# A change to a kernel

A Trainium2 kernel in raw Bass. Each change is traced through the code before it is run; then its result is given, and at the end why.

## The inputs

The reference program's inputs, by name, type and shape:

~~~text
x: float32 [4, 256, 256]
fside_BxS2xS2_0: float32 [4, 256, 256]
ctx_1024: float32 [4, 256, 128]
L0_attn_w_kv_a: float32 [256, 320]
L0_attn_q_a_gamma: float32 [192]
L0_attn_w_qb: float32 [192, 3072]
L0_attn_kv_a_gamma: float32 [64]
L0_attn_w_kvb: float32 [64, 4096]
L0_attn_w_o: float32 [2048, 256]
L0_ffn_router_w: float32 [32, 256]
L0_ffn_e_bias: float32 [32]
L0_ffn_W_gate: float32 [32, 256, 128]
L0_ffn_W_up: float32 [32, 256, 128]
L0_ffn_W_down: float32 [32, 128, 256]
L0_ffn_shared_gate: float32 [256, 256]
L0_ffn_shared_up: float32 [256, 256]
L0_ffn_shared_down: float32 [256, 256]
~~~

## The kernel

This version passes the check below. Parts that the changes do not touch are left out, as marked.

~~~python
from contextlib import ExitStack
import concourse.bass as bass
from concourse import mybir
ALU = mybir.AluOpType
ACT = mybir.ActivationFunctionType
AX = mybir.AxisListType
F32 = mybir.dt.float32
BF16 = mybir.dt.bfloat16
U32 = mybir.dt.uint32
P = 128
B, S, D = 4, 256, 256
NT = B * S // P
NJ = S // P
KD = D // P
NH, DN, DR, DV, QL, KL = 16, 128, 64, 128, 192, 64
DQK = KL + DR
HC = 4
GH = 4
NHU = B * NH
E, TOPK, NG, TKG = 32, 4, 8, 3
# ... lines 21 to 24 left out
XG = 4
NG_E = E // XG
XR = 64
NPAIR = E // 2
# ... lines 29 to 32 left out
FINISH = ("combine", 0), ("mix", 5), ("combine", 1), ("mix", 6), ("combine", 2), ("combine", 3), ("mix", 7), (
# ... lines 34 to 39 stand in the diff
NOSLOT = 4096.0
# ... lines 41 to 47 left out
NLATE = NPAIR + len(MIXED) * P
# ... lines 49 to 55 left out
    ("r_choose", 1), ("r_weights", 2), ("r_pos", 4), ("r_slots", 1)) + tuple((f"scatter{i}", 4) for i in range(NJ * TOPK))
# ... lines 57 to 63 stand in the diff
    ("x_scale", ("s_gate", 0)), ("x_scale", ("s_up", 0)), ("x_scale", ("r_weights", 2)),
# ... lines 65 to 71 left out
SCATTER_AFTER = ("x_qscale", "x_round", "x_qT", "x_mm", "x_smooth2", "x_scale2", "x_back2", "x_qscale2")
# ... lines 73 to 92 stand in the diff
            at += FRONT_NEXT
    units = [(NJ * b + j, c) for b in range(B) for c in range(NH // HC) for j in range(NJ)]
    ahead = 3
    def late(kind, b):
        return ("scatter", b, int(kind[7:])) if kind.startswith("scatter") else (kind, b)
    for b in range(B):
# ... lines 99 to 101 left out
        at = 4 * NH * (b + 1) + Y_AT
# ... lines 103 to 109 left out
        for kind, gap in CROSS_AND_ROUTE:
            at += gap if b < B - 2 else min(gap, 3)
# ... lines 112 to 120 stand in the diff
        for what in ODD_SLOT if hn % 2 else EVEN_SLOT:
# ... lines 122 to 146 left out
    for kind, _ in CROSS_AND_ROUTE:
# ... lines 148 to 169 left out
    steps += [("gather", t) for t in range(NT) if t not in MIXED]
    steps += FINISH
# ... lines 172 to 180 stand in the diff
    "s_gate": [("sg", 1)], "s_up": [("su", 1)], "s_down": [("sd", 1)],
    "xpT": [("xpT", 1)], "gate_up": [("gu", 1)], "hidT": [("hidT", 1)], "down": [("dn", 1)],
    "mix": [("mix", 1)],
}
class Ring:
    def __init__(self, steps):
        self.at = {}
# ... lines 188 to 190 left out
        for step in steps:
# ... lines 192 to 196 left out
            for name, empties in ITEMS.get(step[0], []):
# ... lines 198 to 201 left out
                    n += 1
# ... lines 203 to 210 stand in the diff
    y_dram = nc.dram_tensor("expert_out", (E * XR, D), F32, kind="Internal").ap()
    with ExitStack() as stack:
        def sb(name, shape, dt=F32):
            return stack.enter_context(nc.sbuf_tensor(name, shape, dt))
        def sem(name):
            return stack.enter_context(nc.semaphore(name))
# ... lines 217 to 219 left out
        cst = sb("consts", [P, NCONST])
        id_bf = sb("ident_bf16", [P, P], BF16)
        tri_bf = sb("tri_bf16", [P, P], BF16)
        ones_bf = sb("ones_bf16", [P, P], BF16)
# ... lines 224 to 235 stand in the diff
        reg_b = sb("region_b", [P, 8192])
# ... lines 237 to 248 stand in the diff
        kT = reg_h[:, 1024:2048].rearrange("p (b m) -> p b m", b=B)
        qn0 = reg_h[:, 2048:3072].rearrange("p (t m) -> p t m", t=NT)
        qn1 = reg_h[:, 3072:4096].rearrange("p (t m) -> p t m", t=NT)
# ... lines 252 to 255 left out
        def home(e):
            s = e % NHOME
            if s < SLOTS_A:
                r, o = reg_a, s * WE
            elif s < SLOTS_A + SLOTS_B:
                r, o = reg_b, (s - SLOTS_A) * WE
            else:
                r, o = reg_c, (s - SLOTS_A - SLOTS_B) * WE
            return r[:, o:o + WE]
        def gate_up_of(e):
            return home(e)[:, 0:2 * KD * I].rearrange("p (k m) -> p k m", k=KD)
        def down_of(e):
            return home(e)[:, 2 * KD * I:WE]
        reg_t = sb("region_t", [P, 3072])
        reg_r = sb("region_r", [P, 2048])
        wkva = reg_b[:, 6144:6784].rearrange("p (k n) -> p k n", k=KD)
# ... lines 272 to 276 left out
        hE = reg_r[:, 0:512].rearrange("p (u q) -> p u q", u=2)
# ... lines 278 to 284 stand in the diff
        qa = reg_r[:, 0:1024].rearrange("p (i d) -> p i d", i=4)
        gu = reg_r[:, 1024:2048].rearrange("p (i d) -> p i d", i=4)
        late = reg_r[:, 1024:1024 + NLATE]
        meta = reg_r[:, 1024 + NLATE:1024 + NLATE + 9 * NPAIR].rearrange("p (i m) -> p i m", i=NPAIR)
# ... lines 289 to 295 stand in the diff
        kr = sb("k_rope_tmp", [P, 2, DR])
        qs = sb("q_chunk", [P, 2, HC * DQK])
# ... lines 298 to 302 left out
        mv = sb("mean_var", [P, 3, NT, 2])
# ... lines 304 to 311 stand in the diff
        sm = sb("smooth", [P, B, 36])
        qb = sb("q_bf16", [P, 4, D], BF16)
# ... lines 314 to 316 left out
        h3T = sb("h_moeT", [P, B, KD, S])
# ... lines 318 to 325 left out
        chosen = sb("chosen", [P, NT, E], BF16)
        slotf = sb("slot_f32", [P, 4, NJ * TOPK])
# ... lines 328 to 339 stand in the diff
        bank_emptied = [sem(f"bank_emptied{k}") for k in range(NBANK)]
# ... lines 341 to 347 left out
        sg = {n: sem(n) for n in names}
        scattered = [sem(f"scattered{b}") for b in range(B)]
        y_stored = [sem(f"y_stored{g}") for g in range(NG_E)]
        gathered = [sem(f"gathered{i}") for i in range(8)]
# ... lines 352 to 354 left out
        ident = c_(C_ID, P)
        masks = c_(C_MASK, 2 * P)
        def bank(item):
            return psum[:, ring.at[item][0], :]
        def wait_empty(eng, item):
            k, before, _, _ = ring.at[item]
            if before:
                eng.wait_ge(bank_emptied[k], before)
        def wait_filled(eng, item):
            k, _, filled, _ = ring.at[item]
            eng.wait_ge(bank_filled[k], filled)
        def wait_emptied(eng, item):
            k, _, _, after = ring.at[item]
            eng.wait_ge(bank_emptied[k], after)
        def fills(ins, item):
            ins.then_inc(bank_filled[ring.at[item][0]], 1)
        def empties(ins, item):
            ins.then_inc(bank_emptied[ring.at[item][0]], 1)
        step_no = {}
        for step in steps:
# ... lines 375 to 379 left out
        q_order = [step for step in steps if step[0] == "qT"]
# ... lines 381 to 417 stand in the diff
            for i in range(NZ):
                sp.dma_start(xz[:, n * i:n * (i + 1)], zeros[:, 0:n]).then_inc(sg["xp_zeroed"], 16)
            for p in range(NH // 2):
                wait_emptied(sp, ("prepM", p))
            for e in range(SLOTS_A + 5):
                load_expert(e)
            wait_filled(sp, ("fused", NT - 1))
# ... lines 425 to 432 left out
            wait_emptied(sp, ("h2", B - 1))
            sp.wait_ge(sg["meta_zeroed"], 1)
            sp.dma_start(late, consts[:, NCONST:NCONST + NLATE]).then_inc(ld["late"], 16)
# ... lines 436 to 442 left out
            for side in range(2):
                sp.dma_start(meta[side * XR:side * XR + CAP], slots[side, :, :, W_TOK:]).then_inc(ld["meta"], 16)
# ... lines 445 to 449 left out
            for e in range(NHOME, E):
                if (e - NHOME) % XG == 0:
                    wait_filled(sp, ("dn", (e - NHOME) // XG))
# ... lines 453 to 458 left out
            for i, (_, t) in enumerate(FINISH):
                sp.wait_ge(sg["combined"], i + 1)
                sp.dma_start(ov[:, t, :], xres[:, t, :]).then_inc(sg["out_stored"], 16)
            sp.wait_ge(sg["out_stored"], 16 * NT)
        @block.tensor
        def _(pe):
            def mm(out_, lhsT, rhs, first=True, last=True):
                return nc.tensor.matmul(out_, lhsT, rhs, start=first, stop=last)
# ... lines 467 to 470 left out
            def turn(out_, in_, idn=None):
                return nc.tensor.transpose(out_, in_, ident if idn is None else idn)
            def bf(item):
                return bank(item).bitcast(BF16)
            for step in steps:
                kind, a = step[0], step[1:]
                if kind == "setup":
                    pe.wait_ge(ld["consts"], 16)
                elif kind == "hT":
                    t, = a
                    pe.wait_ge(sg["h_ready"], nth("ln1_stats", t // NJ) + 1)
# ... lines 482 to 485 left out
                elif kind == "fused":
                    t, = a
                    if t == 0:
                        pe.wait_ge(ld["wkva"], 16)
# ... lines 490 to 495 left out
                elif kind == "latT":
                    t, = a
                    pe.wait_ge(sg["lat_ready"], t + 1)
                    wait_empty(pe, step)
# ... lines 500 to 538 stand in the diff
                    wait_empty(pe, step)
                    for i in range(HC):
# ... lines 541 to 545 left out
                elif kind == "scores":
                    hn, = a
                    b, n = hn // NH, hn % NH
                    if n == 0:
                        for j in range(NJ):
                            wait_emptied(pe, ("latT", NJ * b + j))
                    if n % HC == 0:
                        for j in range(NJ):
                            wait_emptied(pe, ("qT", NJ * b + j, n // HC))
# ... lines 555 to 559 left out
                    mm(o[:, P:3 * P], q[:, P:2 * P], kT[:, b, :]).then_inc(sg["scores_ready"], 1)
# ... lines 561 to 586 left out
                elif kind in ("y_first", "y_last"):
# ... lines 588 to 594 left out
                    for i in range(n) if kind == "y_first" else range(n, NH // 2):
                        last = mm(bank(item)[:, 0:D], oT[:, (t // NJ) % 2, i, (t % 2) * P:(t % 2 + 1) * P],
# ... lines 597 to 635 stand in the diff
                    pe.wait_ge(sg["h_ready"], nth("x_stats", b) + 1)
# ... lines 637 to 642 left out
                elif kind == "x_back":
                    b, = a
                    for item, src in ((("xs", b), xsT), (("ws", b), wsT)):
                        if item[0] == "xs":
                            wait_emptied(pe, ("xT", b))
                        else:
                            pe.wait_ge(sg["scaledT_w"], b + 1)
# ... lines 650 to 719 left out
                elif kind == "r_T":
# ... lines 721 to 728 left out
                    fills(last, item)
# ... lines 730 to 736 stand in the diff
                        for k in range(KD):
                            last = mm_halves(bank(item)[:, j * E:(j + 1) * E], h3T[:, b, k, j * P:(j + 1) * P],
                                      rwT[:, k, :], k == 0, k == KD - 1)
                    fills(last, item)
                elif kind == "r_pos":
# ... lines 742 to 751 left out
                    fills(last, item)
                elif kind in ("s_gate", "s_up"):
# ... lines 754 to 760 stand in the diff
                        for k in range(KD):
                            last = mm(bank(item)[:, oh_ * 256:(oh_ + 1) * 256],
                                      shT[:, i, k, oh_ * P:(oh_ + 1) * P], h3T[:, b, k, :], k == 0, k == KD - 1)
                    fills(last, item)
# ... lines 765 to 771 stand in the diff
                        for k in range(2):
                            last = mm(bank(item)[:, j * 256:(j + 1) * 256], act_s[:, b % 2, k, j * P:(j + 1) * P],
                                      shT[:, 2, k, :], k == 0, k == 1)
                    fills(last, item)
                elif kind == "xpT":
# ... lines 777 to 783 left out
                    fills(last, step)
                elif kind == "gate_up":
                    g, = a
                    item = ("gu", g)
                    pe.wait_ge(ld_experts[g], 16 * 3 * XG)
                    for i in range((g * XG * CAP) // 256, min(-(-((g + 1) * XG * CAP + XR - CAP) // 256), NS // 2)):
                        wait_emptied(pe, ("xpT", i))
                    if g == 0:
                        pe.wait_ge(sg["padding_ready"], 1)
# ... lines 793 to 831 left out
        def _(act):
            def copy(out_, in_, scale=1.0):
                return nc.scalar.activation(out_, in_, ACT.Copy, scale=scale)
            for step in steps:
# ... lines 836 to 854 left out
                elif kind == "latT":
                    t, = a
                    wait_filled(act, step)
# ... lines 858 to 869 stand in the diff
                    wait_filled(act, step)
                    if u >= 2:
# ... lines 872 to 878 stand in the diff
                    wait_filled(act, step)
                    C = (NH // HC) * b + c
                    if C >= 2:
                        act.wait_ge(sg["scores_ready"], HC * (C - 1))
# ... lines 883 to 892 left out
                elif kind == "probsT" and a[0] % 2 != PT_DVE:
# ... lines 894 to 897 left out
                    copy(probsT[:, hn % 4, :], ps_pt[:, 0:384]).then_inc(sg["probsT_copied"], 1)
                elif kind == "pv" and a[0] % 2 == 1:
# ... lines 900 to 905 left out
                    if b == 1 and i0 == 0:
# ... lines 907 to 928 stand in the diff
# ... lines 929 to 958 left out
                elif kind == "x_scale2":
# ... lines 960 to 962 left out
                    copy(xsT[:, 0:256], gu[:, 3, :], sm[:, b, 22:23]).then_inc(sg["scaledT_a"], 1)
# ... lines 964 to 1025 left out
        def _(dve):
            v = nc.vector
            chain = [0]
            def link(ins):
                chain[0] += 1
                ins.then_inc(sg["dve_chain"], 1)
                dve.wait_ge(sg["dve_chain"], chain[0])
# ... lines 1033 to 1045 left out
            for step in steps:
# ... lines 1047 to 1050 left out
                elif kind == "ln1_stats":
                    b, = a
                    dve.wait_ge(ld[f"x{b}"], 16)
                    ln_stats(0, b)
                elif kind == "ln1_norm":
# ... lines 1056 to 1060 left out
                    if b == 0:
                        dve.wait_ge(ld["consts"], 16)
                        v.tensor_copy(id_bf[:], ident)
                        v.tensor_copy(tri_bf[:], c_(C_TRI, P)).then_inc(sg["consts_ready"], 1)
# ... lines 1065 to 1078 stand in the diff
                    kp = fused_s[:, QL + KL:QL + KL + DR]
                    o = (t % NJ) * DR
                    v.tensor_tensor(kr[:, 0, :], kp, c_(C_COS + o, DR), ALU.mult)
                    link(v.tensor_tensor(kr[:, 1, :].rearrange("p (two x) -> p two x", two=2)[:, ::-1, :],
# ... lines 1083 to 1101 stand in the diff
                    u = nth(*step)
# ... lines 1103 to 1112 left out
                    v.tensor_tensor(qp, qp,
                                    c_(C_COS + o, DR).rearrange("p (o x) -> p o x", o=1).broadcast_to([P, HC, DR]),
                                    ALU.mult).then_inc(sg["rope_parts"], 1)
# ... lines 1116 to 1141 left out
                elif kind == "y_add":
# ... lines 1143 to 1146 left out
                    if t == NT - 1:
# ... lines 1148 to 1158 stand in the diff
                    b, = a
# ... lines 1160 to 1167 left out
                elif kind == "x_T":
# ... lines 1169 to 1171 left out
                    link(v.tensor_reduce(sm[:, b, 0:2], bank(item).rearrange("p (k t) -> p k t", k=KD), AX.X, ALU.max,
                                         apply_absolute_value=True))
                    v.scalar_tensor_tensor(sm[:, b, 2:4], sm[:, b, 0:2], EPS_Q, rden[:, b, 0:2], ALU.max, ALU.mult
                                           ).then_inc(sg["ratio_ready"], 1)
                elif kind == "x_smooth":
                    b, = a
# ... lines 1178 to 1188 stand in the diff
                    b, = a
                    for i, item in enumerate((("xs", b), ("ws", b))):
                        wait_filled(dve, item)
                        last = v.tensor_reduce(sm[:, b, 10 + 2 * i:12 + 2 * i],
                                               bank(item).rearrange("p (j d) -> p j d", j=2), AX.X, ALU.max,
                                               apply_absolute_value=True)
                    link(last)
                    link(v.tensor_scalar(sm[:, b, 10:14], sm[:, b, 10:14], EPS_Q, 1.0 / QMAX, ALU.max, ALU.mult))
                    v.reciprocal(sm[:, b, 14:18], sm[:, b, 10:14]).then_inc(sg["inv_ready"], 1)
                elif kind == "x_round":
# ... lines 1199 to 1204 left out
                    v.tensor_scalar(qb[:], qa, ROUND, ROUND, ALU.add, ALU.subtract).then_inc(sg["q_ready"], 1)
# ... lines 1206 to 1214 left out
                elif kind == "x_gate":
# ... lines 1216 to 1220 left out
                    v.scalar_tensor_tensor(sm[:, b, 19:20], sm[:, b, 18:19], EPS_Q, rden[:, b, 2:3], ALU.max,
                                           ALU.mult).then_inc(sg["ratio2_ready"], 1)
                elif kind == "x_smooth2":
                    b, = a
                    dve.wait_ge(sg["smooth_root2"], b + 1)
# ... lines 1226 to 1232 stand in the diff
                    item = ("as", b)
                    wait_filled(dve, item)
                    link(v.tensor_reduce(sm[:, b, 23:27], bank(item).rearrange("p (i m) -> p i m", i=4), AX.X, ALU.max,
                                         apply_absolute_value=True))
                    link(v.tensor_scalar(sm[:, b, 23:27], sm[:, b, 23:27], EPS_Q, 1.0 / QMAX, ALU.max, ALU.mult))
                    v.reciprocal(sm[:, b, 27:31], sm[:, b, 23:27]).then_inc(sg["inv2_ready"], 1)
                elif kind == "x_round2":
# ... lines 1240 to 1245 left out
                    v.tensor_scalar(fb, fa, ROUND, ROUND, ALU.add, ALU.subtract).then_inc(sg["q2_ready"], 1)
                elif kind == "x_mm2":
# ... lines 1248 to 1258 left out
                    if b == B - 1:
                        v.memset(meta, 0.0).then_inc(sg["meta_zeroed"], 1)
# ... lines 1261 to 1263 left out
                elif kind == "r_norm":
                    b, = a
                    if b >= 2:
                        dve.wait_ge(scattered[b - 2], 16 * NJ * TOPK)
                        wait_filled(dve, ("h3T", b - 2))
                    ln_normalise(2, b, nth("r_stats", b), lambda j: h3[:, b % 2, j, 0:D])
# ... lines 1270 to 1282 stand in the diff
                    lo = rt[:, 1, 0:2 * n2].rearrange("p (g two) -> p g two", two=2)
# ... lines 1284 to 1381 left out
                    empties(v.scalar_tensor_tensor(es[:, 1, :], es[:, 0, :], 1.0, bank(("sg", b)),
                                                   ALU.add, ALU.mult), ("sg", b))
# ... lines 1384 to 1436 left out
                elif kind == "combine":
# ... lines 1438 to 1441 left out
                    for k in range(TOPK):
                        n = (t % 2) * TOPK + k
                        dve.wait_ge(gathered[n], 16 * (t // 2 + 1))
                        ins = v.scalar_tensor_tensor(xres[:, t, :], gbuf[:, n, :], wtok[:, t, k:k + 1],
# ... lines 1446 to 1450 left out
        def _(pool):
            g = nc.gpsimd
            chain = [0]
            def link(ins):
                chain[0] += 1
                ins.then_inc(sg["pool_chain"], 1)
                pool.wait_ge(sg["pool_chain"], chain[0])
            for step in steps:
# ... lines 1459 to 1513 left out
                elif kind == "gather":
                    t, = a
                    if t == 0:
                        pool.wait_ge(sg["gather_ready"], B)
# ... lines 1518 to 1521 left out
                    for k in range(TOPK):
                        n = (t % 2) * TOPK + k
                        g.indirect_dma_start(
                            out=gbuf[:, n, :], out_offset=None, in_=y_dram,
                            in_offset=bass.IndirectOffsetOnAxis(ap=gath[:, t, k:k + 1], axis=0),
                            bounds_check=E * XR - 1, oob_is_err=False).then_inc(gathered[n], 16)
def shape_constants():
    import numpy as np
    c = np.zeros((P, NCONST + NLATE), np.float32)
    i = np.arange(P)
    c[:, C_ID:C_ID + P] = np.eye(P)
    c[:, C_MASK + P:C_MASK + 2 * P] = np.where(i[None, :] > i[:, None], -1e30, 0.0)
    c[:, C_TRI:C_TRI + P] = i[:, None] < i[None, :]
    freq = (1.0 / np.float32(10000.0) ** (np.arange(0, DR, 2, dtype=np.float32) / np.float32(DR))).astype(np.float32)
    for j in range(NJ):
        angle = (np.arange(P, dtype=np.float32) + np.float32(j * P))[:, None] * freq[None, :]
        cos, sin = np.cos(angle).astype(np.float32), np.sin(angle).astype(np.float32)
        o = j * DR
        c[:, C_COS + o:C_COS + o + DR] = np.concatenate([cos, cos], 1)
        c[:, C_SIN + o:C_SIN + o + DR] = np.concatenate([sin, -sin], 1)
    c[:, C_I32:C_I32 + E] = np.arange(E)
    c[:, C_I8:C_I8 + NG] = np.arange(NG)
    c[:, C_SLOT0:C_SLOT0 + E] = np.arange(E) * CAP
    c[:, C_TOKEN:C_TOKEN + NT] = np.arange(NT)[None, :] * P + i[:, None]
# ... lines 1546 to 1554 stand in the diff
    from concourse import mybir as _mybir
# ... lines 1556 to 1563 stand in the diff
    args.append(nc.dram_tensor("out_0_dram", (B, S, D), F32, kind="ExternalOutput").ap())
# ... lines 1565 to 1567 left out
~~~

## The check

Each version is built for the chip and then run in the instruction-level simulator with its race detector on. The run must end, and the outputs must be finite and agree with the reference within bounds. A version can fail by a data race, a semaphore race, a deadlock, NaN or inf, wrong values, a read of memory that it has not written, or a refusal by the build. The simulator fills memory that was never written with NaN and refuses most reads of bytes that still belong to an earlier tile.

## Change 1, to the kernel above

~~~diff
--- before.py
+++ after.py
@@ -34,6 +34,8 @@
     "combine", 4)
 I = 128
 WE = 2 * KD * I + D
+NVEC = QL + KL + E
+NFOLD = QL + 2 * KL + D
 SM_SCALE = 1.0 / float(DN + DR) ** 0.5
 EPS_LN, EPS_RMS, EPS_Q, QMAX = 1e-5, 1e-6, 1e-6, 127.0
 ROUND = 12582912.0
@@ -57,7 +59,7 @@
 EVEN_SLOT = ("scores", 0, "norm", 1, "q", "probsT", 2, "qT", 3)
 ODD_SLOT = ("norm", "scores", "rope", 0, "probsT", 1, "pv", 2, 3)
 Y_AT, WX_AT, WX_FIRST = 19, 55, 11
-PREP_AT = (5, 12)
+PREP_AT = (4, 0), (5, 3), (6, 10), (7, 13)
 FRONT_AT, FRONT_GAPS, FRONT_NEXT = (6, 36, 50), (0, 2, 5, 8), 4
 FILL = (
     ("x_stats", ("r_groups", 2)), ("x_norm", ("r_best", 2)), ("x_T", ("r_choose", 2)),
@@ -73,20 +75,14 @@
 def plan():
     places = [[] for _ in range(4 * NHU + 200)]
     steps = [("setup",), ("ln1_stats", 0), ("ln1_norm", 0), ("hT", 0), ("hT", 1), ("fused", 0), ("fused", 1),
-             ("prepT", 0), ("latents", 0), ("prepT", 1), ("latents", 1), ("latT", 0), ("prepM", 0),
-             ("prepT", 2), ("latT", 1), ("prepT", 3), ("prepM", 1), ("prepT", 4), ("prepT", 5), ("q", 0, 0),
-             ("rope", 0, 0), ("q", 1, 0), ("prepM", 2), ("rope", 1, 0), ("prepT", 6), ("prepT", 7), ("qT", 0, 0),
-             ("prepM", 3), ("prepT", 8), ("ln1_stats", 1), ("prepT", 9), ("qT", 1, 0), ("q", 0, 1), ("ln1_norm", 1),
-             ("prepM", 4), ("prepT", 10), ("rope", 0, 1), ("prepT", 11)]
-    places[0] += [("prepM", 5)]
-    for p, at in zip((6, 7), PREP_AT):
-        places[at].append(("prepT", 2 * p))
-        places[at + 1].append(("prepT", 2 * p + 1))
-        places[at + 3].append(("prepM", p))
+             ("latents", 0), ("latents", 1), ("prepM", 0), ("latT", 0), ("prepM", 1), ("latT", 1),
+             ("q", 0, 0), ("rope", 0, 0), ("q", 1, 0), ("rope", 1, 0), ("prepM", 2), ("prepM", 3),
+             ("qT", 0, 0), ("qT", 1, 0), ("q", 0, 1), ("rope", 0, 1)]
+    for p, at in PREP_AT:
+        places[at].append(("prepM", p))
     for b, at in zip((1, 2, 3), FRONT_AT):
-        if b > 1:
-            places[at - 4].append(("ln1_stats", b))
-            places[at - 2].append(("ln1_norm", b))
+        places[at - 4].append(("ln1_stats", b))
+        places[at - 2].append(("ln1_norm", b))
         for t in (2 * b, 2 * b + 1):
             for kind, gap in zip(("hT", "fused", "latents", "latT"), FRONT_GAPS):
                 places[at + gap].append((kind, t))
@@ -112,9 +108,6 @@
             if b == B - 2 and kind.startswith("scatter"):
                 break
             places[at].append(late(kind, b))
-    places[4 * 5 + 1].append(("rwT",))
-    for i in range(3):
-        places[4 * (6 + i) + 1].append(("shT", i))
     steps += [("attention",)]
     for hn in range(NHU):
         u = hn // 2 + ahead
@@ -172,9 +165,8 @@
     return steps
 ITEMS = {
     "hT": [("hT", 1)], "fused": [("fused", 1)], "latT": [("latT", 1)],
-    "prepT": [("prepT", 1)], "prepM": [("prepM", 1)],
+    "prepM": [("prepM", 1)],
     "q": [("q", 1)], "qT": [("qT", 1)], "y_first": [("y", 1)],
-    "wx": [("fsT", 1), ("cxT", 1)], "rwT": [("rwT", 1)], "shT": [("shT", 1)],
     "x_T": [("xT", 1)], "x_back": [("xs", 1), ("ws", 1)], "x_qT": [("xqT", 1), ("xb", 1)],
     "x_mm": [("h1", 1)], "x_back2": [("as", 1)], "x_qT2": [("aqT", 1), ("wb", 1)], "x_mm2": [("h2", 1)],
     "r_T": [("h3T", 1)], "r_logit": [("logit", 1)], "r_pos": [("pos", 1)],
@@ -203,8 +195,7 @@
                 self.at[(name,) + step[1:]] = (k, emptied[k], filled[k] + 1, emptied[k] + empties)
                 filled[k] += 1
                 emptied[k] += empties
-def decoder_layer(nc, x, fside, ctx_w, w_kv_a, q_gamma, w_qb, kv_gamma, w_kvb, w_o, router_w, e_bias,
-                  w_gate, w_up, w_down, sh_gate, sh_up, sh_down, consts, out):
+def decoder_layer(nc, x, w_kv_a, vectors, fold, rope0, rope1, fside_t, ctx_t, router_t, shared_t, experts, consts, out):
     steps = plan()
     ring = Ring(steps)
     xp_dram = nc.dram_tensor("expert_rows", (SLOTS, XW), F32, kind="Internal").ap()
@@ -224,12 +215,11 @@
         xres = sb("x_residual", [P, NT, D])
         neg_half = sb("neg_half", [P, 1])
         pos_half = sb("pos_half", [P, 1])
-        gam_q = sb("gamma_q", [P, QL])
-        gam_kv = sb("gamma_kv", [P, KL])
-        bias_e = sb("e_bias", [P, E])
+        vec = sb("vectors", [P, NVEC])
+        gam_q, gam_kv, bias_e = vec[:, 0:QL], vec[:, QL:QL + KL], vec[:, QL + KL:]
         w_mo = sb("w_folded_out", [P, NH // 2, D])
-        fs = sb("fside", [P, B, 2, D])
-        cx = sb("ctx", [P, B, 2, I])
+        fsT = sb("fsideT", [P, B, 512])
+        cxT = sb("ctxT", [P, B, 256])
         rwT = sb("router_wT", [P, KD, E])
         shT = sb("shared_wT", [P, 3, KD, D])
         reg_a = sb("region_a", [P, 6912])
@@ -237,12 +227,12 @@
         reg_c = sb("region_c", [P, 4096])
         reg_g = sb("region_g", [P, 4096])
         reg_h = sb("region_h", [P, 4096])
-        wq0 = reg_a[:, 0:NH * DN].rearrange("p (h m) -> p h m", h=NH)
-        wkq = reg_a[:, 2048:6144].rearrange("p (h m) -> p h m", h=NH)
-        wo = reg_b[:, 0:4096].rearrange("p (h d) -> p h d", h=NH)
+        def folded(h):
+            c, o = h // HC, (h % HC) * NFOLD
+            return reg_b[:, o:o + NFOLD] if c == NH // HC - 1 else reg_a[:, c * HC * NFOLD + o:c * HC * NFOLD + o + NFOLD]
         qT = reg_b[:, 4096:6144].rearrange("p (c h t) -> p c h t", c=2, h=HC)
-        wf0 = reg_c[:, 0:2048].rearrange("p (h m) -> p h m", h=NH)
-        wf1 = reg_c[:, 2048:4096].rearrange("p (h m) -> p h m", h=NH)
+        wf0 = reg_c[:, 0:2048].rearrange("p (c m) -> p c m", c=NH // HC)
+        wf1 = reg_c[:, 2048:4096].rearrange("p (c m) -> p c m", c=NH // HC)
         oT = reg_g[:, :].rearrange("p (b i t) -> p b i t", b=2, i=NH // 2)
         xpT = reg_g[:, 0:KD * (SLOTS + XR - CAP)].rearrange("p (k s) -> p k s", k=KD)
         kv = reg_h[:, 0:1024].rearrange("p (t m) -> p t m", t=NT)
@@ -278,7 +268,6 @@
         hET = reg_r[:, 512:1024].rearrange("p (u q) -> p u q", u=2)
         hn_f = reg_r[:, 0:512].rearrange("p (j d) -> p j d", j=NJ)
         hT_f = reg_r[:, 512:1024].rearrange("p (i m) -> p i m", i=2)
-        wT = reg_g[:, 2048:3328].rearrange("p (i m) -> p i m", i=4)
         fused_s = reg_r[:, 1024:1344]
         sq = reg_r[:, 1408:1664]
         qn = reg_r[:, 1664:1664 + 2 * QL].rearrange("p (i m) -> p i m", i=2)
@@ -289,7 +278,6 @@
         wsel = reg_r[:, 1600:1600 + 5 * NPAIR].rearrange("p (m i) -> p m i", m=5)
         onehot = reg_b[:, 2048:8192].rearrange("p (i t) -> p i t", i=NPAIR)
         zeros = reg_g[:, 3584:4096]
-        rw = reg_g[:, 3328:3584]
         ssq = sb("sum_squares", [P, NT, 2])
         rrms = sb("rrms", [P, NT, 2])
         weps = sb("rms_eps", [P, NT, 2])
@@ -304,8 +292,6 @@
         rstd = sb("rstd", [P, 3, NT])
         vtmp = sb("var_eps", [P, 3, NT])
         h2 = sb("h_cross", [P, NJ, D])
-        fsT = sb("fsideT", [P, 512])
-        cxT = sb("ctxT", [P, 256])
         xsT = sb("x_scaledT", [P, 512])
         wsT = sb("w_scaledT", [P, 512])
         rden = sb("rden", [P, B, 3])
@@ -328,12 +314,10 @@
         scat = sb("slot_scatter", [P, NT, TOPK], U32)
         gath = sb("slot_gather", [P, NT, TOPK], U32)
         wtok = sb("token_weights", [P, NT, TOPK])
-        h3T_flat = h3T[:].rearrange("p b k t -> p (b k t)")
-        shw = h3T_flat[:, 0:1536].rearrange("p (i o d) -> p i o d", i=3, o=2)
         gbuf = reg_b[:, 0:2048].rearrange("p (n d) -> p n d", n=8)
-        ld = {k: sem("ld_" + k) for k in ("consts", "x0", "x1", "x2", "x3", "wkva", "gam", "fs", "cx", "rw", "sh", "bias", "late", "meta")}
-        ld_fold = [sem(f"ld_fold{i}") for i in range(2)]
-        ld_rope_cols = [sem(f"ld_rope_cols{i}") for i in range(2)]
+        ld = {k: sem("ld_" + k) for k in ("consts", "x0", "x1", "x2", "x3", "wkva", "vec", "fs", "cx", "rw", "sh", "late", "meta")}
+        ld_fold = [sem(f"ld_fold{c}") for c in range(NH // HC)]
+        ld_rope_cols = sem("ld_rope_cols")
         ld_experts = [sem(f"ld_experts{g}") for g in range(E // XG)]
         ld_rows = [sem(f"ld_rows{i}") for i in range(NS // 2)]
         bank_filled = [sem(f"bank_filled{k}") for k in range(NBANK)]
@@ -381,37 +365,28 @@
         @block.sync
         def _(sp):
             def load_expert(e):
-                s = ld_experts[e // XG]
-                w = gate_up_of(e)
-                sp.dma_start(w[:, :, 0:I], w_gate[e].rearrange("(k p) i -> p k i", p=P)).then_inc(s, 16)
-                sp.dma_start(w[:, :, I:], w_up[e].rearrange("(k p) i -> p k i", p=P)).then_inc(s, 16)
-                sp.dma_start(down_of(e), w_down[e]).then_inc(s, 16)
-            xt = x.rearrange("b (j p) d -> b p j d", p=P)
-            sp.dma_start(xres[:, 0:2, :], xt[0]).then_inc(ld["x0"], 16)
+                sp.dma_start(home(e), experts[:, e]).then_inc(ld_experts[e // XG], 16)
+            def load_fold(c):
+                n = HC * NFOLD
+                dst = reg_b[:, 0:n] if c == NH // HC - 1 else reg_a[:, c * n:(c + 1) * n]
+                sp.dma_start(dst, fold[:, c]).then_inc(ld_fold[c], 16)
+            sp.dma_start(xres[:, 0:2, :], x[:, 0:2]).then_inc(ld["x0"], 16)
             sp.dma_start(cst[:], consts[:, 0:NCONST]).then_inc(ld["consts"], 16)
-            sp.dma_start(wkva[:], w_kv_a.rearrange("(k p) n -> p k n", p=P)).then_inc(ld["wkva"], 16)
-            sp.dma_start(gam_q[:], q_gamma.partition_broadcast(P)).then_inc(ld["gam"], 16)
-            sp.dma_start(gam_kv[:], kv_gamma.partition_broadcast(P)).then_inc(ld["gam"], 16)
-            wqh = w_qb.rearrange("p (h m) -> p h m", h=NH)
-            kvh = w_kvb.rearrange("p (h m) -> p h m", h=NH)
-            woh = w_o.rearrange("(h p) d -> p h d", p=P)
-            for i in range(2):
-                hs = slice(i * NH // 2, (i + 1) * NH // 2)
-                sp.dma_start(wkq[0:KL, hs], kvh[:, hs]).then_inc(ld_fold[i], 16)
-                sp.dma_start(wq0[:, hs], wqh[0:P, hs, 0:DN]).then_inc(ld_fold[i], 16)
-                sp.dma_start(wkq[KL:P, hs, 0:DN], wqh[P:QL, hs, 0:DN]).then_inc(ld_fold[i], 16)
-                sp.dma_start(wo[:, hs], woh[:, hs]).then_inc(ld_fold[i], 16)
-                sp.dma_start(wf0[:, hs, KL:], wqh[0:P, hs, DN:]).then_inc(ld_rope_cols[i], 16)
-                sp.dma_start(wf1[0:KL, hs, KL:], wqh[P:QL, hs, DN:]).then_inc(ld_rope_cols[i], 16)
-            sp.dma_start(xres[:, 2:4, :], xt[1]).then_inc(ld["x1"], 16)
-            sp.dma_start(xres[:, 4:6, :], xt[2]).then_inc(ld["x2"], 16)
-            sp.dma_start(xres[:, 6:8, :], xt[3]).then_inc(ld["x3"], 16)
-            sp.dma_start(fs[:], fside.rearrange("b (o p) d -> p b o d", p=P)).then_inc(ld["fs"], 16)
-            sp.dma_start(cx[:], ctx_w.rearrange("b (o p) i -> p b o i", p=P)).then_inc(ld["cx"], 16)
-            sp.dma_start(rw[0:E, :], router_w).then_inc(ld["rw"], 16)
-            sp.dma_start(bias_e[:], e_bias.partition_broadcast(P)).then_inc(ld["bias"], 16)
-            for i, w in enumerate((sh_gate, sh_up, sh_down)):
-                sp.dma_start(shw[:, i], w.rearrange("(o p) d -> p o d", p=P)).then_inc(ld["sh"], 16)
+            sp.dma_start(wkva, w_kv_a).then_inc(ld["wkva"], 16)
+            sp.dma_start(vec[:], vectors).then_inc(ld["vec"], 16)
+            load_fold(0)
+            sp.dma_start(wf0[:, :, HC * KL:], rope0).then_inc(ld_rope_cols, 16)
+            sp.dma_start(wf1[0:KL, :, HC * KL:], rope1).then_inc(ld_rope_cols, 16)
+            load_fold(1)
+            sp.dma_start(xres[:, 2:4, :], x[:, 2:4]).then_inc(ld["x1"], 16)
+            load_fold(2)
+            load_fold(3)
+            sp.dma_start(xres[:, 4:6, :], x[:, 4:6]).then_inc(ld["x2"], 16)
+            sp.dma_start(xres[:, 6:8, :], x[:, 6:8]).then_inc(ld["x3"], 16)
+            sp.dma_start(fsT[:], fside_t).then_inc(ld["fs"], 16)
+            sp.dma_start(cxT[:], ctx_t).then_inc(ld["cx"], 16)
+            sp.dma_start(rwT[:], router_t).then_inc(ld["rw"], 16)
+            sp.dma_start(shT[:], shared_t).then_inc(ld["sh"], 16)
             sp.wait_ge(sg["zeros_ready"], 1)
             xz = xp_dram.rearrange("(p a) d -> p (a d)", p=P)
             n = SLOTS * XW // P // NZ
@@ -500,39 +475,31 @@
                     turn(bank(step)[:, 0:P], qn[:, t % 2, 0:P])
                     turn(bank(step)[:, P:2 * P], kv[:, t, :])
                     fills(turn(bank(step)[0:64, 2 * P:3 * P], qn[:, t % 2, P:QL]), step)
-                elif kind == "prepT":
-                    h, = a
-                    if h % (NH // 2) == 0:
-                        pe.wait_ge(ld_fold[h // (NH // 2)], 16 * 4)
-                    wait_empty(pe, step)
-                    turn(bank(step)[:, 0:P], wq0[:, h, :])
-                    turn(bank(step)[:, P:2 * P], wkq[:, h, 0:DN])
-                    fills(turn(bank(step)[:, 256:320], wkq[0:KL, h, DN:], ident[0:KL, 0:KL]), step)
                 elif kind == "prepM":
                     p, = a
-                    wait_emptied(pe, ("prepT", 2 * p))
-                    wait_emptied(pe, ("prepT", 2 * p + 1))
+                    pe.wait_ge(ld_fold[2 * p // HC], 16)
                     wait_empty(pe, step)
                     for i in range(2):
-                        w = wT[:, (2 * p + i) % 4, :]
-                        wkT = w[:, P:P + KL]
+                        w = folded(2 * p + i)
+                        wkT = w[:, QL:QL + KL]
                         mm_halves(bank(step)[:, i * KL:(i + 1) * KL], w[:, 0:P], wkT)
-                        mm(bank(step)[0:64, 128 + i * KL:128 + (i + 1) * KL], w[:, P + KL:2 * P], wkT)
+                        mm(bank(step)[0:64, 128 + i * KL:128 + (i + 1) * KL], w[:, P:QL], wkT)
                     for i in range(2):
-                        last = mm(bank(step)[i * KL:(i + 1) * KL, 256:512], wT[:, (2 * p + i) % 4, 256:320], wo[:, 2 * p + i, :])
+                        w = folded(2 * p + i)
+                        last = mm(bank(step)[i * KL:(i + 1) * KL, 256:512], w[:, QL + KL:QL + 2 * KL], w[:, QL + 2 * KL:])
                     fills(last, step)
                 elif kind == "q":
                     t, c = a
                     if t < NJ:
                         for p in range(HC * c // 2, HC * (c + 1) // 2):
                             wait_emptied(pe, ("prepM", p))
-                        pe.wait_ge(ld_rope_cols[HC * c // (NH // 2)], 32)
+                        pe.wait_ge(ld_rope_cols, 32)
                     if nth(*step) == 0:
                         pe.wait_ge(sg["tail_rows_zero"], 2)
                     wait_emptied(pe, ("latT", t))
                     wait_empty(pe, step)
-                    mm(bank(step), qn0[:, t, :], wf0[:, HC * c:HC * (c + 1), :], True, False)
-                    fills(mm(bank(step), qn1[:, t, :], wf1[:, HC * c:HC * (c + 1), :], False, True), step)
+                    mm(bank(step), qn0[:, t, :], wf0[:, c, :], True, False)
+                    fills(mm(bank(step), qn1[:, t, :], wf1[:, c, :], False, True), step)
                 elif kind == "qT":
                     u = nth(*step)
                     pe.wait_ge(sg["rope_added"], u + 1)
@@ -597,39 +564,6 @@
                                   w_mo[:, i, :], i == 0, i == NH // 2 - 1)
                     if kind == "y_last":
                         fills(last, item)
-                elif kind == "wx":
-                    b, = a
-                    item = ("fsT", b)
-                    if b == 0:
-                        pe.wait_ge(ld["fs"], 16)
-                        pe.wait_ge(ld["cx"], 16)
-                    wait_empty(pe, item)
-                    for k in range(KD):
-                        for o in range(2):
-                            last = turn(bank(item)[:, k * 256 + o * P:k * 256 + (o + 1) * P],
-                                        fs[:, b, o, k * P:(k + 1) * P])
-                    fills(last, item)
-                    item = ("cxT", b)
-                    wait_empty(pe, item)
-                    for o in range(2):
-                        last = turn(bank(item)[:, o * P:(o + 1) * P], cx[:, b, o, :])
-                    fills(last, item)
-                elif kind == "rwT":
-                    pe.wait_ge(ld["rw"], 16)
-                    wait_empty(pe, step)
-                    for k in range(KD):
-                        last = turn(bank(step)[:, k * E:(k + 1) * E], rw[0:E, k * P:(k + 1) * P], ident[0:E, 0:E])
-                    fills(last, step)
-                elif kind == "shT":
-                    i, = a
-                    if i == 0:
-                        pe.wait_ge(ld["sh"], 48)
-                    wait_empty(pe, step)
-                    for k in range(KD):
-                        for o in range(2):
-                            last = turn(bank(step)[:, k * 256 + o * P:k * 256 + (o + 1) * P],
-                                        shw[:, i, o, k * P:(k + 1) * P])
-                    fills(last, step)
                 elif kind == "x_T":
                     b, = a
                     item = ("xT", b)
@@ -730,7 +664,8 @@
                 elif kind == "r_logit":
                     b, = a
                     item = ("logit", b)
-                    wait_emptied(pe, ("rwT",))
+                    if b == 0:
+                        pe.wait_ge(ld["rw"], 16)
                     wait_emptied(pe, ("h3T", b))
                     wait_empty(pe, item)
                     for j in range(NJ):
@@ -754,7 +689,8 @@
                     b, = a
                     i = ("s_gate", "s_up").index(kind)
                     item = (("sg", "su")[i], b)
-                    wait_emptied(pe, ("shT", i))
+                    if b == 0:
+                        pe.wait_ge(ld["sh"], 16)
                     wait_emptied(pe, ("h3T", b))
                     wait_empty(pe, item)
                     for oh_ in range(2):
@@ -765,7 +701,6 @@
                 elif kind == "s_down":
                     b, = a
                     item = ("sd", b)
-                    wait_emptied(pe, ("shT", 2))
                     wait_emptied(pe, ("su", b))
                     wait_empty(pe, item)
                     for j in range(NJ):
@@ -858,12 +793,6 @@
                     copy(qn0[:, t, :], bank(step)[:, 0:P])
                     copy(kT[:, t // 2, (t % 2) * P:(t % 2 + 1) * P], bank(step)[:, P:2 * P])
                     empties(copy(qn1[0:KL, t, :], bank(step)[0:64, 2 * P:3 * P]), step)
-                elif kind == "prepT" and a[0] % 2 == 0:
-                    h, = a
-                    wait_filled(act, step)
-                    if h >= 4:
-                        wait_filled(act, ("prepM", h // 2 - 2))
-                    empties(copy(wT[:, h % 4, :], bank(step)[:, 0:320]), step)
                 elif kind == "q":
                     t, c = a
                     u = nth(*step)
@@ -872,7 +801,8 @@
                         wait_filled(act, q_order[u - 2])
                     if u >= 2:
                         act.wait_ge(sg["rope_added"], u - 1)
-                    empties(copy(qs[:, u % 2], bank(step), SM_SCALE), step)
+                    empties(copy(qs[:, u % 2].rearrange("p (h two x) -> p two h x", h=HC, two=2),
+                                 bank(step).rearrange("p (two h x) -> p two h x", two=2, h=HC), SM_SCALE), step)
                 elif kind == "qT":
                     t, c = a
                     b = t // NJ
@@ -907,22 +837,6 @@
                         act.wait_ge(sg["xp_zeroed"], 16 * NZ)
                     copy(oT[:, b % 2, i0:i0 + 2, :].rearrange("p i t -> p (i t)"), ps_o
                          ).then_inc(sg["heads_copied"], 1)
-                elif kind == "wx":
-                    b, = a
-                    if b >= 1:
-                        act.wait_ge(sg["scaledT_w"], b)
-                        act.wait_ge(sg["scaledT_c"], b)
-                    wait_filled(act, ("fsT", b))
-                    empties(copy(fsT[:], bank(("fsT", b))), ("fsT", b))
-                    wait_filled(act, ("cxT", b))
-                    empties(copy(cxT[:], bank(("cxT", b))[:, 0:256]), ("cxT", b))
-                elif kind == "rwT":
-                    wait_filled(act, step)
-                    empties(copy(rwT[:].rearrange("p k e -> p (k e)"), bank(step)[:, 0:KD * E]), step)
-                elif kind == "shT":
-                    i, = a
-                    wait_filled(act, step)
-                    empties(copy(shT[:, i].rearrange("p k d -> p (k d)"), bank(step)), step)
                 elif kind == "x_scale":
                     b, = a
                     act.wait_ge(sg["smooth_ready"], b + 1)
@@ -1065,14 +979,14 @@
                 elif kind == "latents":
                     t, = a
                     if t == 0:
-                        dve.wait_ge(ld["gam"], 32)
+                        dve.wait_ge(ld["vec"], 16)
                     dve.wait_ge(sg["rms_ready"], t + 1)
                     wait_emptied(dve, ("fused", t))
                     if t >= 2:
                         wait_filled(dve, ("latT", t - 2))
-                    v.scalar_tensor_tensor(qn[:, t % 2, :], fused_s[:, 0:QL], rrms[:, t, 0:1], gam_q[:],
+                    v.scalar_tensor_tensor(qn[:, t % 2, :], fused_s[:, 0:QL], rrms[:, t, 0:1], gam_q,
                                            ALU.mult, ALU.mult)
-                    v.scalar_tensor_tensor(kv[:, t, 0:KL], fused_s[:, QL:QL + KL], rrms[:, t, 1:2], gam_kv[:],
+                    v.scalar_tensor_tensor(kv[:, t, 0:KL], fused_s[:, QL:QL + KL], rrms[:, t, 1:2], gam_kv,
                                            ALU.mult, ALU.mult)
                     if t >= 1:
                         dve.wait_ge(sg["lat_ready"], t)
@@ -1083,19 +997,13 @@
                                          kp.rearrange("p (two x) -> p two x", two=2),
                                          c_(C_SIN + o, DR).rearrange("p (two x) -> p two x", two=2), ALU.mult))
                     v.tensor_tensor(kv[:, t, KL:], kr[:, 0, :], kr[:, 1, :], ALU.add).then_inc(sg["lat_ready"], 1)
-                elif kind == "prepT" and a[0] % 2 == 1:
-                    h, = a
-                    wait_filled(dve, step)
-                    if h >= 4:
-                        wait_filled(dve, ("prepM", h // 2 - 2))
-                    empties(v.tensor_copy(wT[:, h % 4, :], bank(step)[:, 0:320]), step)
                 elif kind == "prepM":
                     p, = a
                     wait_filled(dve, step)
                     pb = bank(step)
-                    v.tensor_copy(wf0[:, 2 * p:2 * p + 2, 0:KL], pb[:, 0:128].rearrange("p (h m) -> p h m", h=2))
-                    v.tensor_copy(wf1[0:KL, 2 * p:2 * p + 2, 0:KL],
-                                  pb[0:64, 128:256].rearrange("p (h m) -> p h m", h=2))
+                    o = (p % 2) * 2 * KL
+                    v.tensor_copy(wf0[:, p // 2, o:o + 2 * KL], pb[:, 0:128])
+                    v.tensor_copy(wf1[0:KL, p // 2, o:o + 2 * KL], pb[0:64, 128:256])
                     empties(v.tensor_copy(w_mo[:, p, :], pb[:, 256:512]), step)
                 elif kind == "rope":
                     t, c = a
@@ -1148,11 +1056,12 @@
                         v.memset(xpT[:, :, SLOTS:], 0.0).then_inc(sg["padding_ready"], 1)
                 elif kind == "wx":
                     b, = a
-                    wait_emptied(dve, ("fsT", b))
-                    v.tensor_reduce(rden[:, b, 0:2], fsT[:].rearrange("p (k o) -> p k o", k=KD), AX.X, ALU.max,
+                    if b == 0:
+                        dve.wait_ge(ld["fs"], 16)
+                        dve.wait_ge(ld["cx"], 16)
+                    v.tensor_reduce(rden[:, b, 0:2], fsT[:, b].rearrange("p (k o) -> p k o", k=KD), AX.X, ALU.max,
                                     apply_absolute_value=True)
-                    wait_emptied(dve, ("cxT", b))
-                    link(v.tensor_reduce(rden[:, b, 2:3], cxT[:], AX.X, ALU.max, apply_absolute_value=True))
+                    link(v.tensor_reduce(rden[:, b, 2:3], cxT[:, b], AX.X, ALU.max, apply_absolute_value=True))
                     link(v.tensor_scalar(rden[:, b, :], rden[:, b, :], EPS_Q, None, ALU.max))
                     link(v.reciprocal(rden[:, b, :], rden[:, b, :]))
                 elif kind == "x_stats":
@@ -1178,11 +1087,10 @@
                     dve.wait_ge(sg["smooth_root"], b + 1)
                     link(v.tensor_scalar(sm[:, b, 6:8], sm[:, b, 4:6], EPS_Q, None, ALU.max))
                     v.reciprocal(sm[:, b, 8:10], sm[:, b, 6:8]).then_inc(sg["smooth_ready"], 1)
-                    wait_emptied(dve, ("fsT", b))
                     if b >= 1:
                         wait_filled(dve, ("as", b - 1))
                     for k in range(KD):
-                        last = v.tensor_scalar(wsT[:, k * 256:(k + 1) * 256], fsT[:, k * 256:(k + 1) * 256],
+                        last = v.tensor_scalar(wsT[:, k * 256:(k + 1) * 256], fsT[:, b, k * 256:(k + 1) * 256],
                                                sm[:, b, 6 + k:7 + k], None, ALU.mult)
                     last.then_inc(sg["scaledT_w"], 1)
                 elif kind == "x_back":
@@ -1226,7 +1134,7 @@
                     link(v.tensor_scalar(sm[:, b, 21:22], sm[:, b, 20:21], EPS_Q, None, ALU.max))
                     v.reciprocal(sm[:, b, 22:23], sm[:, b, 21:22]).then_inc(sg["smooth_ready2"], 1)
                     wait_filled(dve, ("ws", b))
-                    v.tensor_scalar(wsT[:, 0:256], cxT[:], sm[:, b, 21:22], None, ALU.mult
+                    v.tensor_scalar(wsT[:, 0:256], cxT[:, b], sm[:, b, 21:22], None, ALU.mult
                                     ).then_inc(sg["scaledT_c"], 1)
                 elif kind == "x_back2":
                     b, = a
@@ -1270,13 +1178,11 @@
                 elif kind == "r_groups":
                     b, = a
                     wait_emptied(dve, ("logit", b))
-                    if b == 0:
-                        dve.wait_ge(ld["bias"], 16)
                     link(v.tensor_scalar(sc[:, 0, :], sc[:, 0, :], 1.0, None, ALU.add))
                     link(v.reciprocal(sc[:, 1, :], sc[:, 0, :]))
                     link(v.tensor_tensor(
                         sc[:, 2, :].rearrange("p (j e) -> p j e", j=NJ), sc[:, 1, :].rearrange("p (j e) -> p j e", j=NJ),
-                        bias_e[:].rearrange("p (o e) -> p o e", o=1).broadcast_to([P, NJ, E]), ALU.add))
+                        bias_e.rearrange("p (o e) -> p o e", o=1).broadcast_to([P, NJ, E]), ALU.add))
                     n2 = NJ * NG
                     quad = sc[:, 2, :].rearrange("p (g two x) -> p g two x", two=2, x=2)
                     hi = rt[:, 0, 0:2 * n2].rearrange("p (g two) -> p g two", two=2)
@@ -1546,9 +1452,34 @@
     c[:, C_EXPERT:C_EXPERT + NPAIR] = 2 * np.arange(NPAIR)[None, :] + i[:, None] // XR
     c[:, C_MIXED:] = np.concatenate([np.arange(t * P, (t + 1) * P) for t in MIXED])
     return c
-_INS = ['x', 'fside_BxS2xS2_0', 'ctx_1024', 'L0_attn_w_kv_a', 'L0_attn_q_a_gamma', 'L0_attn_w_qb',
-        'L0_attn_kv_a_gamma', 'L0_attn_w_kvb', 'L0_attn_w_o', 'L0_ffn_router_w', 'L0_ffn_e_bias', 'L0_ffn_W_gate',
-        'L0_ffn_W_up', 'L0_ffn_W_down', 'L0_ffn_shared_gate', 'L0_ffn_shared_up', 'L0_ffn_shared_down']
+def laid_out(inputs):
+    import numpy as np
+    f = {n: np.asarray(a) for n, a in inputs.items()}
+    wqb = f["L0_attn_w_qb"].reshape(QL, NH, DN + DR)
+    wkvb = f["L0_attn_w_kvb"].reshape(KL, NH, 2 * DN)
+    wo = f["L0_attn_w_o"].reshape(NH, P, D)
+    fold = np.concatenate([wqb[:, :, 0:DN].transpose(2, 1, 0), wkvb[:, :, 0:DN].transpose(2, 1, 0),
+                           wkvb[:, :, DN:].transpose(2, 1, 0), wo.transpose(1, 0, 2)], 2)
+    tiled = lambda a, k: a.reshape((k, P) + a.shape[1:]).swapaxes(0, 1)
+    gate, up, down = (f["L0_ffn_W_" + n] for n in ("gate", "up", "down"))
+    gate_up = np.concatenate([gate, up], 2).reshape(E, KD, P, 2 * I).transpose(2, 0, 1, 3).reshape(P, E, 2 * KD * I)
+    shared = [tiled(f["L0_ffn_shared_" + n].T, KD) for n in ("gate", "up", "down")]
+    vectors = np.concatenate([f["L0_attn_q_a_gamma"], f["L0_attn_kv_a_gamma"], f["L0_ffn_e_bias"]])
+    given = {
+        "x": tiled(f["x"].reshape(B * S, D), NT),
+        "w_kv_a": tiled(f["L0_attn_w_kv_a"], KD),
+        "vectors": np.broadcast_to(vectors[None], (P, NVEC)),
+        "fold": fold.reshape(P, NH // HC, HC * NFOLD),
+        "rope0": wqb[0:P, :, DN:].reshape(P, NH // HC, HC * DR),
+        "rope1": wqb[P:, :, DN:].reshape(KL, NH // HC, HC * DR),
+        "fside_t": f["fside_BxS2xS2_0"].reshape(B, D, KD, P).transpose(3, 0, 2, 1).reshape(P, B, 2 * D),
+        "ctx_t": f["ctx_1024"].transpose(2, 0, 1),
+        "router_t": tiled(f["L0_ffn_router_w"].T, KD),
+        "shared_t": np.stack(shared, 1),
+        "experts": np.concatenate([gate_up, down.transpose(1, 0, 2)], 2),
+        "consts": shape_constants(),
+    }
+    return {n: np.ascontiguousarray(a) for n, a in given.items()}
 def kernel(**inputs):
     import numpy as _np
     import concourse.bacc as _bacc
@@ -1556,8 +1487,7 @@
     from concourse.bass_utils import run_bass_kernel_spmd as _run
     nc = _bacc.Bacc("TRN2", target_bir_lowering=False, num_devices=1)
     arrays, args = {}, []
-    given = {name: _np.ascontiguousarray(inputs[name]) for name in _INS}
-    given["shape_constants"] = shape_constants()
+    given = laid_out(inputs)
     for name, a in given.items():
         arrays[f"in_{name}_dram"] = a
         args.append(nc.dram_tensor(f"in_{name}_dram", a.shape, _mybir.dt.from_np(a.dtype), kind="ExternalInput").ap())
~~~

### Trace

1. Hunks in order.
 - Constants: adds `NVEC`, `NFOLD`; `PREP_AT` becomes four (p, place) pairs.
 - `plan()`: drops `prepT`, `rwT`, `shT`; reorders the opening; `ln1_stats`/`ln1_norm` for b=1 move into `places`.
 - `ITEMS`: drops the banks of `prepT`, `wx`, `rwT`, `shT`.
 - Signature: twelve inputs, already laid out.
 - SBUF: `vec` replaces three tensors; `fsT`/`cxT` gain a b axis; `folded(h)` lives in `reg_a`/`reg_b`; `wf0`/`wf1` are indexed by chunk; `wT`, `rw`, `shw` go.
 - Semaphores: `ld["vec"]`, four `ld_fold`, one `ld_rope_cols`.
 - SP: `load_expert` becomes one DMA; `load_fold` is added; the other loads are rewritten.
 - PE: `prepT`, `wx`, `rwT`, `shT` blocks go; `prepM`, `q`, `r_logit`, `s_gate`/`s_up`, `s_down` waits change.
 - ACT: transposing copies go; the `q` copy permutes.
 - DVE: `latents`, `prepM`, `wx`, `x_smooth`, `x_smooth2`, `r_groups` are adapted.
 - Host: `laid_out` builds the arrays.

2. Fold sizes. `NFOLD` = 192 + 128 + 256 = 576 and HC*NFOLD = 2304. Chunks 0 to 2 fill `reg_a` 0:6912, exactly its width. Chunk 3 takes `reg_b` 0:2304, below `qT` at 4096 and `wkva` at 6144. `folded(15)` has c=3 and o=1728, so it ends at 2304. The indexing holds.

3. Fold contents. Is each slice what the matmul expects? The host concatenates q (192 wide), the key part (64), the value part (64) and wo (256). PE reads `w[:, 0:P]`, `w[:, P:QL]`, `w[:, QL:QL + KL]`, `w[:, QL + KL:QL + 2 * KL]` and the rest. These are q rows 0:128, q rows 128:192, keys, values and wo, the same operands that the transposes used to make. Correct.

4. Fold waits. `ld_fold[c]` receives one DMA, hence 16. `pe.wait_ge(ld_fold[2 * p // HC], 16)` picks chunk 0 for p=0,1, chunk 1 for p=2,3 and chunk 3 for p=6,7. Each wait needs the full count, which is what the Trainium skill's DMA page requires for landed data. `ld_rope_cols` gets two DMAs, and `wait_ge(..., 32)` needs both.

5. `prepM` and `q` layout. DVE writes `wf0[:, p // 2, o:o + 128]` with o = 0 or 128, so columns 0:256 of chunk c hold four heads of 64. Rope columns 256:512 come from `rope0`, of shape (P, 4, 256). The product is 512 fp32 columns, one 2 KiB bank. ACT views the bank as (two h x) with h=4 and x=64, and writes `qs` as (h two x), restoring 128 columns per head. Both views have the same shape, and ScalarE may read PSUM. Closed.

6. Does the new order leave a `q` ahead of its `prepM`? Opening steps hold `prepM` 0 to 3, which covers chunks 0 and 1. With `ahead = 3`, unit 4, (0, 2), comes at hn=2 and unit 6, (0, 3), at hn=6. If a slot spans four places, as `4 * NH * (b + 1) + Y_AT` suggests, these are places 8 and 24 onward. `prepM` 4, 5 sit at 0, 3 and `prepM` 6, 7 at 10, 13. All precede. The placing loop is partly left out, so this rests on that spacing. For b=1, at=6 gives places 2 and 4 before `hT` at 6.

7. Reuse of the fold region by experts. WE = 2*2*128 + 256 = 768, so nine homes fill `reg_a`. If `SLOTS_A` is 9 (its line is left out), the next five take `reg_b` 0:3840. SP first runs `wait_emptied(sp, ("prepM", p))` for all eight p. Each emptying follows PE's fill, so the last reads of the fold are done. No race is found there.

8. Context and weights. `wx` on DVE now waits `ld["fs"]` and `ld["cx"]` at b=0; the later DVE reads of `fsT[:, b]` and `cxT[:, b]` follow those waits on the same queue. The removed ACT waits protected two shared buffers, the old `fsT` and `cxT` without a b axis, that no longer exist. `rwT` has `pe.wait_ge(ld["rw"], 16)` at the first `r_logit`. `shT` has its wait at the first `s_gate`/`s_up`, and `s_down` follows `wait_emptied(pe, ("su", b))`. `bias_e` is in `vec`, which DVE waits for at `latents` 0, so removing the `bias` wait leaves no gap.

9. Host arrays. The keys of `given` run x, w_kv_a, vectors, fold, rope0, rope1, fside_t, ctx_t, router_t, shared_t, experts, consts, matching the signature. `fside_t` is (P, 4, 512), `ctx_t` (P, 4, 256), `experts` (P, 32, 768), and each DMA's sides agree in shape. Expert row order is gate/up per k and then down, matching `gate_up_of` and `down_of`. No shape refusal follows.

10. Expert loads. The old body issued three DMAs per expert, each `then_inc(s, 16)`, which made 48 per expert. The new body is `sp.dma_start(home(e), experts[:, e]).then_inc(ld_experts[e // XG], 16)`, which makes 16. With XG = 4 a group's semaphore reaches 4 * 16 = 64. Who waits on it? In PE's `gate_up`: `pe.wait_ge(ld_experts[g], 16 * 3 * XG)`, that is 192. This line lies between the hunks at old lines 765 and 858, so the change leaves it as it was.

11. Can anything else raise `ld_experts[0]` from 64 to 192? Its printed increment is only in `load_expert`, whose printed loops are over `range(SLOTS_A + 5)` and, for the later experts, `range(NHOME, E)`. Each semaphore covers four experts. Reaching 192 would take twelve loads indexed to group 0. An index of 4 or more goes to another group, since the semaphore is `e // XG`. Some load lines (453 to 458) are left out, but one load per expert is what the old threshold itself counted: 4 * 48 = 192.

12. Consequence. PE stops at `gate_up` 0 with the semaphore at 64. The queue cannot pass it, so `("dn", 0)` is never filled. SP, in `wait_filled(sp, ("dn", (e - NHOME) // XG))`, waits for PE, and the gathers and `combine` need expert outputs that never come. `sp.wait_ge(sg["out_stored"], 16 * NT)` is not met.

13. Weighing. The arithmetic of folding, `q`, context and routing closes, and no race or illegal operand appears before the experts. The stalled wait is certain on every schedule, because the threshold is three times the attainable count. No output is stored after it, so wrong values cannot be the first report. The forecast is a hang at the first expert group's `gate_up`.

Verdict before the run: it deadlocks (chance of passing: 2 in 100).

### Result

The version deadlocked.

~~~text
DeadlockException: Deadlock detected!
simulate(): machine quiescent with 14 timeline(s) still parked — deadlock:
  Core 0: PE is stuck at I-1942 (EventSemaphore, just before kernel.py:441): ld_experts0 (Sem118) is 64 and must be >= 192. Everything found on this core that adds to it has run; SP I-91 (DMACopy, kernel.py:368) is the last in program order.
  Core 0: SP is stuck at I-130 (DMACopy, kernel.py:368): bank_filled3 (Sem134) is 6 and must be >= 7. PE I-1994 (Matmult, kernel.py:441) would add 1, but comes 44 instructions after I-1
~~~

## Trying a fix

Steps 10 to 12 found this fault. The message's `ld_experts0` at 64 against 192 is four loads of 16 against `16 * 3 * XG`; PE parks there, and SP's wait for `bank_filled3` at 7 follows from it. The repair tried here brings the threshold to one DMA per expert.

~~~diff
--- before.py
+++ after.py
@@ -721,5 +721,5 @@
                     g, = a
                     item = ("gu", g)
-                    pe.wait_ge(ld_experts[g], 16 * 3 * XG)
+                    pe.wait_ge(ld_experts[g], 16 * XG)
                     for i in range((g * XG * CAP) // 256, min(-(-((g + 1) * XG * CAP + XR - CAP) // 256), NS // 2)):
                         wait_emptied(pe, ("xpT", i))
~~~

With `16 * XG` the wait asks for 64, exactly what four single-DMA expert loads add, so it passes only after all four have landed and no partial count can satisfy it. The same expression serves every group. The risk is a second fault hidden behind the first, in the expert stage or in values from the new host layouts. The trace found those sizes and orders consistent, so a pass is likely. Chance of passing: 88 in 100.

The patched version passed the check.

The pass confirms that the threshold was the fault and that the forecast hidden faults do not show in the simulator; the patched version was not run on a chip. The patch cures the fault and gives up nothing: the merged load stays, and the wait still asks for all four loads of a group. The other hunks passed only together, so none is proven alone.

## Why change 1 failed

A wait for at least a count can pass only if the increments on its semaphore reach that count. That rule comes from the code and the message. Before the change, three DMAs of 16 per expert gave 4 * 48 = 192, which met the same line. By the Trainium skill's DMA page, only the full count means that all the data has landed, so the wait cannot go lower than 64. A chip should hang too (inferred, not run), since the message finds nothing further on this core that raises that semaphore.

The trace in hindsight. Steps 10 and 11 decided it and hold, as does step 12 on the stall of SP. Step 3 is loose in one clause: the transposes made the q, key and value operands, but the old kernel loaded `wo` directly and PE read it untransposed. The counts recompute: 4 * 576 = 2304, 3 * 2304 = 6912, 2*2*128 + 256 = 768.

Step 6 rested on a placing loop partly left out, and step 7 on the unprinted `SLOTS_A`. Step 11 noted load lines left out, and the message closes that doubt, since everything found that adds has run. The patched version passed with the rest of the change unaltered, which supports steps 2 to 9 in the simulator only.

To carry over. When a change alters how much is added to a semaphore, as when several DMAs that increment it are merged into one, recount every wait on that semaphore, including waits in lines the diff does not touch.
